# A change to a kernel

A Trainium2 kernel in Tile for eight cores. Each change is traced through the code before it is run; then its result is given, and at the end why.

## The reference

~~~python
import numpy as np
import jax
import jax.numpy as jnp
def _softmax(x, axis=-1):
    return jax.nn.softmax(x, axis=axis)
def _gelu(x):
    return jax.nn.gelu(x, approximate=True)
def _silu(x):
    return jax.nn.silu(x)
def _sigmoid(x):
    return jax.nn.sigmoid(x)
def _layernorm(x, axis=-1, eps=1e-05):
    m = jnp.mean(x, axis=axis, keepdims=True)
    v = jnp.var(x, axis=axis, keepdims=True)
    return (x - m) / jnp.sqrt(v + eps)
def _scatter_add(tgt, idx, src, axis=0):
    return tgt.at[idx].add(src)
def _segment_sum(src, seg, n):
    return jax.ops.segment_sum(src, seg, n)
kernel_name = 'mk_cond_seq_d1_seqx_r4_7206e9'
def setup_float32(seed: int=0):
    np.random.seed(seed)
    _w = jnp.asarray
    def _rec_inputs():
        import jax
        import jax.numpy as jnp
        _rk = jax.random.key(0)
        x = -0.0002928 + 1 * jax.random.normal(jax.random.fold_in(_rk, 1), (16, 256, 256), jnp.float32)
        _lenS = 256 - jax.random.randint(jax.random.fold_in(_rk, 7), (16,), 0, max(1, 256 // 4) + 1, jnp.int32)
        _lenS2 = 256 - jax.random.randint(jax.random.fold_in(_rk, 8), (16,), 0, max(1, 256 // 4) + 1, jnp.int32)
        cond_1024 = 0.000887014 + 1.03683 * jax.random.normal(jax.random.fold_in(_rk, 11), (16, 256), jnp.float32)
        return (x, cond_1024)
    x, cond_1024 = _rec_inputs()
    def _L0_cond_setup():
        import jax, jax.numpy as jnp
        import numpy as np
        B, N, D = (2, 512, 256)
        H, HD = (16, 64)
        E, DD = (8, 1024)
        EPS = 1e-05
        def _ln(x, g, b):
            m = jnp.mean(x, axis=-1, keepdims=True)
            v = jnp.var(x, axis=-1, keepdims=True)
            return (x - m) * jax.lax.rsqrt(v + EPS) * g + b
        key = jax.random.key(0)
        ks = jax.random.split(key, 16)
        s = 0.02
        return {'x': jax.random.normal(ks[0], (B, N, D), jnp.float32), 't': jax.random.normal(ks[1], (B, 1, D), jnp.float32), 'W_ada': jax.random.normal(ks[2], (D, D), jnp.float32) * s, 'b_ada': jnp.zeros((D,), jnp.float32), 'ln1_g': jnp.ones((D,), jnp.float32), 'ln1_b': jnp.zeros((D,), jnp.float32), 'Wqkv': jax.random.normal(ks[3], (3 * H * HD, D), jnp.float32) * s, 'qn_g': jnp.ones((HD,), jnp.float32), 'qn_b': jnp.zeros((HD,), jnp.float32), 'kn_g': jnp.ones((HD,), jnp.float32), 'kn_b': jnp.zeros((HD,), jnp.float32), 'Wout': jax.random.normal(ks[4], (D, H * HD), jnp.float32) * s, 'mlp_g': jnp.ones((D,), jnp.float32), 'mlp_b': jnp.zeros((D,), jnp.float32), 'Wgate': jax.random.normal(ks[5], (E, D), jnp.float32) * s, 'fc1s': jax.random.normal(ks[6], (E, DD, D), jnp.float32) * s, 'b1s': jnp.zeros((E, DD), jnp.float32), 'fc2s': jax.random.normal(ks[7], (E, D, DD), jnp.float32) * s, 'b2s': jnp.zeros((E, D), jnp.float32)}
    _L0_cond_all = _L0_cond_setup()
    _L0_cond_in = {k: v for k, v in _L0_cond_all.items() if k in ('W_ada', 'b_ada', 'ln1_g', 'ln1_b', 'Wqkv', 'qn_g', 'qn_b', 'kn_g', 'kn_b', 'Wout', 'mlp_g', 'mlp_b', 'Wgate', 'fc1s', 'b1s', 'fc2s', 'b2s')}
    del _L0_cond_all
    return {'x': x, 'cond_1024': cond_1024, 'L0_cond_W_ada': _L0_cond_in['W_ada'], 'L0_cond_b_ada': _L0_cond_in['b_ada'], 'L0_cond_ln1_g': _L0_cond_in['ln1_g'], 'L0_cond_ln1_b': _L0_cond_in['ln1_b'], 'L0_cond_Wqkv': _L0_cond_in['Wqkv'], 'L0_cond_qn_g': _L0_cond_in['qn_g'], 'L0_cond_qn_b': _L0_cond_in['qn_b'], 'L0_cond_kn_g': _L0_cond_in['kn_g'], 'L0_cond_kn_b': _L0_cond_in['kn_b'], 'L0_cond_Wout': _L0_cond_in['Wout'], 'L0_cond_mlp_g': _L0_cond_in['mlp_g'], 'L0_cond_mlp_b': _L0_cond_in['mlp_b'], 'L0_cond_Wgate': _L0_cond_in['Wgate'], 'L0_cond_fc1s': _L0_cond_in['fc1s'], 'L0_cond_b1s': _L0_cond_in['b1s'], 'L0_cond_fc2s': _L0_cond_in['fc2s'], 'L0_cond_b2s': _L0_cond_in['b2s']}
def reference_float32(x, cond_1024, L0_cond_W_ada, L0_cond_b_ada, L0_cond_ln1_g, L0_cond_ln1_b, L0_cond_Wqkv, L0_cond_qn_g, L0_cond_qn_b, L0_cond_kn_g, L0_cond_kn_b, L0_cond_Wout, L0_cond_mlp_g, L0_cond_mlp_b, L0_cond_Wgate, L0_cond_fc1s, L0_cond_b1s, L0_cond_fc2s, L0_cond_b2s):
    import jax
    import jax.numpy as jnp
    def _L0_cond_ref(x, t, W_ada, b_ada, ln1_g, ln1_b, Wqkv, qn_g, qn_b, kn_g, kn_b, Wout, mlp_g, mlp_b, Wgate, fc1s, b1s, fc2s, b2s):
        import jax, jax.numpy as jnp
        import numpy as np
        B, N, D = (2, 512, 256)
        H, HD = (16, 64)
        E, DD = (8, 1024)
        EPS = 1e-05
        def _ln(x, g, b):
            m = jnp.mean(x, axis=-1, keepdims=True)
            v = jnp.var(x, axis=-1, keepdims=True)
            return (x - m) * jax.lax.rsqrt(v + EPS) * g + b
        b, n, d = x.shape
        shift = jax.nn.silu(t) @ W_ada.T + b_ada
        h = _ln(x, ln1_g, ln1_b) + shift
        qkv = (h @ Wqkv.T).reshape(b, n, 3, H, HD)
        q = _ln(qkv[:, :, 0].transpose(0, 2, 1, 3), qn_g, qn_b)
        k = _ln(qkv[:, :, 1].transpose(0, 2, 1, 3), kn_g, kn_b)
        v = qkv[:, :, 2].transpose(0, 2, 1, 3)
        scores = jnp.einsum('bhnd,bhmd->bhnm', q, k) / jnp.sqrt(jnp.float32(HD))
        attn = jax.nn.softmax(scores, axis=-1)
        o = jnp.einsum('bhnm,bhmd->bhnd', attn, v)
        o = o.transpose(0, 2, 1, 3).reshape(b, n, H * HD)
        x = x + o @ Wout.T
        tok = x.reshape(-1, d)
        bs = tok.shape[0]
        gate = jax.nn.softmax(tok @ Wgate.T, axis=-1)
        k_cap = bs // E
        vals, idx = jax.lax.top_k(gate.T, k_cap)
        idx_flat = idx.T.reshape(-1)
        w = vals.T
        g = _ln(tok[idx_flat], mlp_g, mlp_b).reshape(k_cap, E, d)
        y = jnp.einsum('ked,ehd->keh', g, fc1s) + b1s
        y = jax.nn.gelu(y, approximate=True)
        y = jnp.einsum('keh,edh->ked', y, fc2s) + b2s
        y = y * w[..., None]
        tok = tok.at[idx_flat].add(y.reshape(-1, d))
        return tok.reshape(x.shape)
    x = _L0_cond_ref(x, cond_1024[:, None, :], L0_cond_W_ada, L0_cond_b_ada, L0_cond_ln1_g, L0_cond_ln1_b, L0_cond_Wqkv, L0_cond_qn_g, L0_cond_qn_b, L0_cond_kn_g, L0_cond_kn_b, L0_cond_Wout, L0_cond_mlp_g, L0_cond_mlp_b, L0_cond_Wgate, L0_cond_fc1s, L0_cond_b1s, L0_cond_fc2s, L0_cond_b2s)
    return x
_drawn_inputs = setup_float32
def setup_float32(seed=0):
    import zlib
    import numpy as np
    out = dict(_drawn_inputs(seed))
    spreads = {'L0_cond_b_ada': (0.0, 0.387),
     'L0_cond_ln1_g': (1.0, 0.6),
     'L0_cond_ln1_b': (0.0, 0.392),
     'L0_cond_qn_g': (1.0, 0.6),
     'L0_cond_qn_b': (0.0, 0.8),
     'L0_cond_kn_g': (1.0, 0.6),
     'L0_cond_kn_b': (0.0, 2.0),
     'L0_cond_mlp_g': (1.0, 0.6),
     'L0_cond_mlp_b': (0.0, 2.0),
     'L0_cond_b1s': (0.0, 0.8),
     'L0_cond_b2s': (0.0, 0.421)}
    factors = {}
    for name, (base, spread) in spreads.items():
        noise = np.random.default_rng([zlib.crc32(name.encode()), seed]).standard_normal(out[name].shape)
        drawn = base * np.exp(spread * noise) if base else spread * noise
        out[name] = jnp.asarray(drawn.astype(out[name].dtype))
    for name, factor in factors.items():
        out[name] = (out[name] * factor).astype(out[name].dtype)
    return out
def setup_inputs():
    return {k: jnp.asarray(v).astype(jnp.bfloat16) for k, v in setup_float32(0).items()}
def reference(**inputs):
    out = reference_float32(**{k: v.astype(jnp.float32) for k, v in inputs.items()})
    return jax.tree.map(lambda v: v.astype(jnp.bfloat16), out)
~~~

## The kernel

This version passes the check below. Parts that the changes do not touch are left out, as marked.

~~~python
import ml_dtypes
import numpy as np
import concourse.bass as bass
import concourse.tile as tile
from concourse import mybir
from concourse.replica_groups import CoreAddress, get_dma_mask_from_physical, logical_to_physical_core_id
from concourse.kernels.custom_comms.mesh import tile_mesh_allgather_device, tile_mesh_alltoall_device
BF = mybir.dt.bfloat16
F32 = mybir.dt.float32
AF = mybir.ActivationFunctionType
ALU = mybir.AluOpType
AX = mybir.AxisListType
ALL = ("core_a", "core_b", "hbm")
GROUPS = [list(range(8))]
def input_shard_spec():
    return {
        "x": (ALL, None, None),
        "cond_1024": (ALL, None),
        "L0_cond_fc1s": (ALL, None, None),
        "L0_cond_fc2s": (ALL, None, None),
    }
I32 = mybir.dt.int32
C0, DC = -0.45, 0.1
NS = 112
HN = 4 * NS
def _vpos(c):
    def jj(c):
        return c % 4 if c < 8 else (c + 2) % 4
    half = jj(c) // 2
    return jj(c), half, [k for k in range(16) if jj(k) // 2 == half].index(c)
def _consts():
# ... lines 32 to 43 left out
    b["iota"] = np.tile(p[None, :].astype(float), (128, 1))
# ... lines 45 to 52 left out
    f["cgrid"] = np.tile((C0 + DC * np.arange(16))[None, :], (128, 1))
# ... lines 54 to 57 left out
def _pack(d, dt):
    offs, arrs, o = {}, [], 0
    for k, v in d.items():
        v2 = v.reshape(v.shape[0], -1)
        offs[k] = (o, v.shape)
        o += v2.shape[1]
        arrs.append(v2)
    return np.ascontiguousarray(np.concatenate(arrs, 1).astype(dt)), offs, o
def _ind():
    ind = np.zeros((8, 8, NS))
    for e in range(8):
        ind[e, e] = 1
    return ind.reshape(8, 8 * NS).astype(ml_dtypes.bfloat16)
def kernel(tc, ins, outs):
    nc = tc.nc
    V, S, P, T, G = nc.vector, nc.scalar, nc.gpsimd, nc.tensor, nc.sync
    I = {k.replace("L0_cond_", ""): v for k, v in ins.items()}
# ... lines 75 to 77 left out
    with ExitStack() as st:
        sb = st.enter_context(tc.tile_pool(name="sb", bufs=1))
        wk = st.enter_context(tc.tile_pool(name="wk", bufs=2))
        s1x = ExitStack()
        s1 = s1x.enter_context(tc.tile_pool(name="s1", bufs=1))
        s0x = ExitStack()
        s0 = s0x.enter_context(tc.tile_pool(name="s0", bufs=1))
        psx = ExitStack()
        ps = psx.enter_context(tc.tile_pool(name="ps", bufs=1, space=bass.MemoryType.PSUM))
        def psA(dt=F32, shape=None, nm="psA"):
            return ps.tile(shape or [128, 1024], dt, name=nm, tag="A", bufs=2)
        def psB(dt=F32, shape=None, nm="psB"):
            return ps.tile(shape or [128, 512], dt, name=nm, tag="B", bufs=3)
        def psC(dt=F32, shape=None, nm="psC"):
            return ps.tile(shape or [128, 512], dt, name=nm, tag="C", bufs=1)
# ... lines 93 to 95 left out
        for d, nm in zip(_consts(), cnames):
            f32 = nm == "cf"
            arr, offs, n = _pack(d, np.float32 if f32 else ml_dtypes.bfloat16)
            t = sb.tile([128, n], F32 if f32 else BF, name=nm)
# ... lines 100 to 104 left out
        K = packs
        def cload(eng, i):
            t, src = loads[i]
            eng.dma_start(out=t[0:src.shape[0]], in_=src[:, :])
        vec = s0.tile([32, 256], BF, name="vec")
        V.memset(vec[:], 0.0)
        vec2 = s0.tile([32, 256], BF, name="vec2")
        V.memset(vec2[:], 0.0)
        dum = sb.tile([128, 512], BF, name="dum")
        V.memset(dum[:], 0.0)
        ind = sb.tile([128, 8, NS], BF, name="ind")
        b1s = sb.tile([128, 1024], BF, name="b1s")
        b2s = sb.tile([128, 256], BF, name="b2s")
        x_sb = sb.tile([128, 4, 256], BF, name="x_sb")
# ... lines 119 to 121 left out
        cnd = sb.tile([2, 256], BF, name="cnd")
        S.dma_start(out=cnd[:], in_=cond[:, :])
# ... lines 124 to 126 left out
        wada = s0.tile([128, 2, 256], BF, name="wada")
        G.dma_start(out=wada[:], in_=I["W_ada"][:, :].rearrange("(c p) d -> p c d", p=128))
        wqkv = s0.tile([128, 24, 256], BF, name="wqkv")
# ... lines 130 to 134 left out
        fc1 = s0.tile([128, 8, 256], BF, name="fc1")
        G.dma_start(out=fc1[:], in_=I["fc1s"][0, :, :].rearrange("(c p) d -> p c d", p=128))
        fc2 = s0.tile([128, 2, 1024], BF, name="fc2")
# ... lines 138 to 142 left out
        wout = s0.tile([128, 2, 1024], BF, name="wout")
        G.dma_start(out=wout[:], in_=I["Wout"][:, :].rearrange("(c p) d -> p c d", p=128))
        wg = sb.tile([8, 256], BF, name="wg")
        G.dma_start(out=wg[:], in_=I["Wgate"][:, :])
        rst = s0.tile([128, 512], BF, name="rst")
# ... lines 148 to 157 left out
        ones = sb.tile([128, 128], BF, name="ones")
        P.memset(ones[:], 1.0)
        onesf = sb.tile([128, 128], F32, name="onesf")
        P.memset(onesf[:], 1.0)
        o512 = sb.tile([128, 128], BF, name="o512")
        P.memset(o512[:], 1.0 / 512)
        iota8 = sb.tile([128, NS, 8], BF, name="iota8")
        P.tensor_copy(iota8[:], K["iota"][:, 0:NS].unsqueeze(2).to_broadcast([128, NS, 8]))
        epsc = sb.tile([128, 1], F32, name="epsc")
        V.memset(epsc[:], 1e-5)
        vsb = s1.tile([128, 4, 16, 65], BF, name="vsb")
        P.memset(vsb[:, :, :, 64:65], 1.0)
        PE_, DVE_, ACT_ = mybir.EngineType.PE, mybir.EngineType.DVE, mybir.EngineType.Activation
        def transp(dst, src):
            k = src.shape[0]
            T.transpose(dst, src, ident[:k, :k])
        def rsqrt_ops(dst, v, n, iters=2):
            w = wk.tile([128, n], F32, name="nr_w", tag="nr_w")
            vh = wk.tile([128, n], F32, name="nr_vh", tag="nr_vh")
            a = wk.tile([128, n], F32, name="nr_a", tag="nr_a")
            y = wk.tile([128, n], I32, name="nr_y", tag="nr_y")
            yf = y[:].bitcast(F32)
            def s_w(): V.tensor_scalar_add(w[:], v, 1e-5)
            def s_y(): V.tensor_scalar(y[:], w[:].bitcast(I32), 1, None, op0=ALU.logical_shift_right)
            def s_vh(): V.tensor_scalar(vh[:], w[:], -0.5, None, op0=ALU.mult)
            def s_y2(): V.tensor_scalar(y[:], y[:], -1.0, float(0x5F3759DF), op0=ALU.mult, op1=ALU.add)
            steps = [s_w, s_y, s_vh, s_y2]
            for it in range(iters):
                def s_1(): V.tensor_mul(a[:], yf, yf)
                def s_2(): V.tensor_mul(a[:], a[:], vh[:])
                def s_3(last=(it == iters - 1)): V.scalar_tensor_tensor(dst if last else yf, in0=a[:], scalar=1.5, in1=yf, op0=ALU.add, op1=ALU.mult)
                steps += [s_1, s_2, s_3]
            return steps
        def rsqrt_nr(dst, v, n):
            for s_ in rsqrt_ops(dst, v, n):
                s_()
        def ln_stats(src, j, stt, mv):
            V.bn_stats(out=stt[:, j, :], in_=src[:, j, :])
            V.bn_aggr(out=mv[:, j, :], in_=stt[:, j, :])
# ... lines 197 to 199 left out
        def warm(n):
            for _ in range(n):
                T.matmul(vs[:], lhsT=dum[:, 0:128], rhs=dum[:], start=True, stop=True)
        warm(7)
        z = s0.tile([128, 4, 256], BF, name="z")
        stt1 = wk.tile([128, 4, 6], F32, name="stt", tag="stt")
        mv1 = wk.tile([128, 4, 2], F32, name="mv", tag="mv")
        rs1 = wk.tile([128, 4], F32, name="rs", tag="rs")
# ... lines 208 to 211 left out
        V.bn_aggr(out=mv1[:, 3, :], in_=stt1[:, 3, :])
        nr = rsqrt_ops(rs1[:], mv1[:, :, 1], 4)
        for s_ in nr[:6]:
            s_()
        sps = psB(BF, [128, 2, 2])
        for kk in range(2):
            transp(sps[:, kk, :], cnd[:, kk * 128:(kk + 1) * 128])
        sg = sb.tile([128, 2, 2], F32, name="sg")
        S.activation(sg[:], sps[:], AF.Exp, scale=-1.0)
        V.tensor_scalar_add(sg[:], sg[:], 1.0)
        nr[6]()
        V.reciprocal(sg[:], sg[:])
        nr[7]()
        wps = psB(BF, [128, 2, 256])
        for c in range(2):
            for kk in range(2):
                transp(wps[:, kk, c * 128:(c + 1) * 128], wada[:, c, kk * 128:(kk + 1) * 128])
        wadaT = s0.tile([128, 2, 256], BF, name="wadaT")
        S.copy(wadaT[:], wps[:])
        vps = psB(BF, [128, 2, 32])
        for kk in range(2):
            transp(vps[:, kk, :], vec[:, kk * 128:(kk + 1) * 128])
        vc = sb.tile([128, 2, 32], F32, name="vc")
        slT = sb.tile([128, 2, 2], BF, name="slT")
        V.tensor_mul(slT[:], sg[:], sps[:])
        nr[8]()
        V.tensor_copy(vc[:], vps[:])
        nr[9]()
        bsum = sb.tile([128, 2, 1], F32, name="bsum")
        V.tensor_add(bsum[:], vc[:, :, 1:2], vc[:, :, 2:3])
        wT = s0.tile([128, 2, 3072], BF, name="wT")
        def centre(c0, engs):
            for kk in range(2):
                tp = psB()
                for c in range(4):
                    T.matmul(tp[:, c * 128:(c + 1) * 128], lhsT=wqkv[:, c0 + c, kk * 128:(kk + 1) * 128], rhs=K["cblk"], start=True, stop=True)
                dst = wT[:, kk, c0 * 128:(c0 + 4) * 128]
                engs[kk](dst, tp[:])
        def x_transp(kk):
            tp = psA(BF, [128, 512])
            for j in range(4):
                transp(tp[:, j * 128:(j + 1) * 128], x_sb[:, j, kk * 128:(kk + 1) * 128])
            S.copy(xT[:, kk, :], tp[:])
        xT = sb.tile([128, 2, 512], BF, name="xT")
# ... lines 256 to 262 left out
        shift = sb.tile([128, 2, 2], F32, name="shift")
# ... lines 264 to 269 left out
        hT = s0.tile([128, 2, 512], BF, name="hT")
        tps_ = []
        for kk in range(2):
# ... lines 273 to 276 left out
        for kk in range(2):
            for b in range(2):
                V.tensor_scalar(hT[:, kk, b * 256:(b + 1) * 256], tps_[kk][:, b * 256:(b + 1) * 256], vc[:, kk, 0:1], shift[:, kk, b:b + 1], op0=ALU.mult, op1=ALU.add)
        qkT = s1.tile([128, 16, 512], BF, name="qkT")
        sqs = {}
        def qk(c):
            qp = psB() if order.index(c) % 3 == 2 else psA(F32, [128, 512])
            for kk in range(2):
                T.matmul(qp[:], lhsT=wT[:, kk, c * 128:(c + 1) * 128], rhs=hT[:, kk, :], start=(kk == 0), stop=(kk == 1))
            S.copy(qkT[:, c, :], qp[:])
            sq = s0.tile([128, 512], BF, name="sq", tag="sq", bufs=7)
            V.tensor_mul(sq[:], qkT[:, c, :], qkT[:, c, :])
            sqs[c] = sq
        def varm(c0):
            for c in range(c0, c0 + 4):
                j = _vpos(c)[0]
                g = c // 4
                T.matmul(vs[32 * j:32 * j + 32, :], lhsT=K["ob"][:, 6 - 2 * g:38 - 2 * g], rhs=sqs.pop(c)[:], start=(c0 == 0), stop=(c0 == 12))
        vT = [None, None]
        def v_transp(kk):
            tp = psB(BF, [128, 1024])
            for c in range(8):
                transp(tp[:, c * 128:(c + 1) * 128], wqkv[:, 16 + c, kk * 128:(kk + 1) * 128])
            V.tensor_copy(wT[:, kk, 2048:3072], tp[:])
        gain = sb.tile([128, 1], F32, name="gain")
        bq = sb.tile([128, 1], F32, name="bq")
        vc2 = sb.tile([128, 2, 32], F32, name="vc2")
# ... lines 304 to 322 left out
        def v_proj(j, eng):
            vp = psA()
            for nn in range(2):
                for kk in range(2):
                    T.matmul(vp[:, nn * 512:(nn + 1) * 512], lhsT=hT[:, kk, j * 128:(j + 1) * 128], rhs=wT[:, kk, 2048 + nn * 512:2048 + (nn + 1) * 512], start=(kk == 0), stop=(kk == 1))
            eng(vsb[:, j, :, 0:64], vp[:].rearrange("p (h d) -> p h d", h=16))
        fcT = s0.tile([128, 4096], BF, name="fcT")
# ... lines 330 to 347 left out
        lnv = s0.tile([128, 512], F32, name="lnv")
        rhi = s0.tile([128, 512], BF, name="rhi")
        S.activation(lnv[:], vs[:], AF.Ln, bias=epsc[:])
        for b in range(2):
            S.activation(lnv[:, b * 256:(b + 1) * 256], lnv[:, b * 256:(b + 1) * 256], AF.Exp, scale=-0.5)
        fc_transp(0, V.tensor_copy)
        fc_transp(1, V.tensor_copy)
# ... lines 355 to 357 left out
        for b in range(2):
            bs = slice(b * 256, (b + 1) * 256)
            V.tensor_copy(rhi[:, bs], lnv[:, bs])
            V.scalar_tensor_tensor(rst[:, bs], in0=rhi[:, bs], scalar=K["mlo"], in1=lnv[:, bs], op0=ALU.mult, op1=ALU.add)
        v_proj(2, S.copy)
        oT = sb.tile([128, 8, 512], BF, name="oT")
        recs = sb.tile([128, 16, 4], F32, name="recs")
        wall = sb.tile([128, 8, 4096], BF, name="wall")
        wgT = sb.tile([128, 2, 8], BF, name="wgT")
        woT = sb.tile([128, 8, 264], BF, name="woT")
        def bcast(c, ts=slice(0, 512)):
            _, half, idx = _vpos(c)
            hs = slice(64 * half, 64 * half + 64)
            bc = psB()
            T.matmul(bc[:, ts], lhsT=K["sel"][hs, idx, :], rhs=rst[hs, ts], start=True, stop=True)
            return bc
        def norm(c, bc, ts=slice(0, 512)):
            if c < 8:
                tmp = s0.tile([128, 512], BF, name="qtmp", tag="qtmp", bufs=3)
                V.scalar_tensor_tensor(tmp[:, ts], in0=qkT[:, c, ts], scalar=gain[:], in1=bc[:, ts], op0=ALU.mult, op1=ALU.mult)
                (V if c < 2 else P).tensor_scalar_add(qkT[:, c, ts], tmp[:, ts], bq[:])
            else:
                V.tensor_mul(qkT[:, c, ts], qkT[:, c, ts], bc[:, ts])
        def scores(u):
            pr, b = u // 2, u % 2
            sp = psA()
            spv = sp[:].rearrange("p (h m n) -> p h m n", h=2, m=2)
            for m in range(2):
                for h in range(2):
                    hp = slice(h * 64, (h + 1) * 64)
                    T.matmul(spv[:, h, m, :], lhsT=qkT[hp, 8 + pr, b * 256 + m * 128:b * 256 + (m + 1) * 128], rhs=qkT[hp, pr, b * 256:(b + 1) * 256], start=True, stop=True)
            pt = s0.tile([128, 2, 2, 256], BF, name="pt", tag="pt", bufs=3)
            S.activation(pt[:].rearrange("p h m n -> p (h m n)"), sp[:], AF.Exp, scale=0.125)
            return pt
        def attend(u, pt):
            pr, b = u // 2, u % 2
            op = psB(F32, [128, 2, 2, 65])
            for n in range(2):
                for h in range(2):
                    for m in range(2):
                        T.matmul(op[:, n, h, :], lhsT=pt[:, h, m, n * 128:(n + 1) * 128], rhs=vsb[:, b * 2 + m, pr * 2 + h, :], start=(m == 0), stop=(m == 1))
            rec = recs[:, u, :].rearrange("p (n h o) -> p n h o", n=2, h=2)
            V.reciprocal(rec, op[:, :, :, 64:65])
            ob = s0.tile([128, 2, 2, 64], BF, name="ob", tag="ob", bufs=3)
            V.tensor_tensor(out=ob[:], in0=op[:, :, :, 0:64], in1=rec.to_broadcast([128, 2, 2, 64]), op=ALU.mult)
            return ob
        def back(u, ob):
            pr, b = u // 2, u % 2
            otp = psC(BF, [128, 256])
            for n in range(2):
                transp(otp[:, n * 128:(n + 1) * 128], ob[:, n, :, :].rearrange("p h d -> p (h d)"))
            (S.copy if u < 9 else V.tensor_copy)(oT[:, pr, b * 256:(b + 1) * 256], otp[:])
        def wo_transp(hh):
            tp = psB(BF, [128, 4, 256])
            for c4 in range(4):
                for dc in range(2):
                    c = hh * 4 + c4
                    transp(tp[:, c4, dc * 128:(dc + 1) * 128], wout[:, dc, c * 128:(c + 1) * 128])
            V.tensor_copy(woT[:, hh * 4:(hh + 1) * 4, 0:256], tp[:])
        def wg_transp():
            gp = psB(BF, [128, 2, 8])
            for kk in range(2):
                transp(gp[:, kk, :], wg[:, kk * 128:(kk + 1) * 128])
            V.tensor_copy(wgT[:], gp[:])
        def wo_gate():
            gps = psB(F32, [128, 8, 8])
            for c in range(8):
                for dc in range(2):
                    T.matmul(gps[:, c, :], lhsT=wout[:, dc, c * 128:(c + 1) * 128], rhs=wgT[:, dc, :], start=(dc == 0), stop=(dc == 1))
            V.tensor_copy(woT[:, :, 256:264], gps[:])
# ... lines 428 to 446 left out
        for u in range(16):
            if 0 < u < 15:
                pts[u + 1] = scores(u + 1)
            if u % 2 == 0 and u // 2 + 2 < 8:
                pr2 = u // 2 + 2
                bk, bq_ = bcast(8 + pr2), bcast(pr2)
                norm(8 + pr2, bk)
            obs[u] = attend(u, pts.pop(u))
            if u:
                back(u - 1, obs.pop(u - 1))
            if u % 2 == 0 and u // 2 + 2 < 8:
                norm(pr2, bq_)
            if u in fill:
                fill[u]()
        back(15, obs.pop(15))
        fm.close()
        x2 = sb.tile([128, 4, 256], F32, name="x2")
        stt2 = sb.tile([128, 4, 6], F32, name="stt2")
        mv2 = sb.tile([128, 4, 2], F32, name="mv2")
        prob = sb.tile([128, 8, 4], F32, name="prob")
        pje = prob[:].rearrange("p e j -> p j e")
        s0x.close()
        s1x.close()
        psx.close()
        s2 = st.enter_context(tc.tile_pool(name="s2", bufs=1, reuse_waits="tile"))
        ps2 = st.enter_context(tc.tile_pool(name="ps2", bufs=1, space=bass.MemoryType.PSUM, reuse_waits="tile"))
        def psH(dt=F32, shape=None, nm="psH"):
            return ps2.tile(shape or [128, 512], dt, name=nm, tag="H", bufs=6)
        def psK(dt=F32, shape=None, nm="psK"):
            return ps2.tile(shape or [128, 512], dt, name=nm, tag="K", bufs=1)
        def psL(dt=F32, shape=None, nm="psL"):
            return ps2.tile(shape or [128, 512], dt, name=nm, tag="L", bufs=1)
        every = s2.tile([128, 7, 4, 256], BF, name="every")
        P.memset(every[:], 0.0)
        vals = nc.dram_tensor("gate_vals", [32, 128], F32)
        man = ExitStack()
        man.enter_context(tc.manual_schedule(engines={PE_, DVE_, ACT_}))
        def idle(n):
            dps = psK(F32, [128, 512])
            for _ in range(n):
                T.matmul(dps[:], lhsT=dum[:, 0:128], rhs=dum[:], start=True, stop=True)
        nmx = sb.tile([128, 4], F32, name="nmx")
        ex = sb.tile([128, 4, 8], F32, name="ex")
        sm = sb.tile([128, 4, 1], F32, name="sm")
        for j in range(4):
            yp = psH(F32, [128, 264])
            for c in range(8):
                T.matmul(yp[:], lhsT=oT[:, c, j * 128:(j + 1) * 128], rhs=woT[:, c, :], start=(c == 0), stop=False)
            for kk in range(2):
                T.matmul(yp[:, 256:264], lhsT=xT[:, kk, j * 128:(j + 1) * 128], rhs=wgT[:, kk, :], start=False, stop=(kk == 1))
            V.tensor_reduce(out=nmx[:, j:j + 1], in_=yp[:, 256:264], axis=AX.X, op=ALU.max, negate=True)
            if j < 3:
                V.tensor_add(x2[:, j, :], yp[:, 0:256], x_sb[:, j, :])
            S.activation(ex[:, j, :], yp[:, 256:264], AF.Exp, bias=nmx[:, j:j + 1], accum_out=sm[:, j, :])
            if j < 3:
                ln_stats(x2, j, stt2, mv2)
            else:
                V.tensor_add(x2[:, j, :], yp[:, 0:256], x_sb[:, j, :])
        S.preload_act_table(AF.Gelu_apprx_tanh)
        V.reciprocal(sm[:], sm[:])
        V.tensor_tensor(out=pje, in0=ex[:], in1=sm[:].to_broadcast([128, 4, 8]), op=ALU.mult)
        rs2 = wk.tile([128, 4], F32, name="rs", tag="rs")
        nr = rsqrt_ops(rs2[:], mv2[:, :, 1], 4)
        pq = sb.tile([128, 2, 8, 4], BF, name="pq")
        V.tensor_scalar_add(pq[:, 0], prob[:], -0.125)
        idle(4)
        ptp = psH(F32, [32, 128])
        T.matmul(ptp[:], lhsT=prob[:].rearrange("p e j -> p (e j)"), rhs=K["identf"], start=True, stop=True)
        probT = sb.tile([32, 128], F32, name="probT")
        V.tensor_mul(pq[:, 1], pq[:, 0], pq[:, 0])
        ln_stats(x2, 3, stt2, mv2)
        nr[0]()
        stp = psH(F32, [128, 16])
        for j in range(4):
            T.matmul(stp[:], lhsT=o512[:], rhs=pq[:, :, :, j].rearrange("p t e -> p (t e)"), start=(j == 0), stop=(j == 3))
        idle(7)
        nr[1]()
        nr[2]()
        m2 = sb.tile([128, 8], F32, name="m2")
        S.activation(m2[:], stp[:, 0:8], AF.Square)
        S.copy(probT[:], ptp[:])
        tile_mesh_alltoall_device(tc, vals[:, :], probT[:], "R (S j) f -> S (R j) f", replica_groups=GROUPS, stream="p")
        vbs = s2.tile([128, 1024], F32, name="vbs")
        vsrc = vals[:, :].flatten().rearrange("(g n) -> g n", g=4).unsqueeze(1).to_broadcast([4, 32, 1024])
        G.dma_start(out=vbs[:], in_=vsrc)
        u1 = sb.tile([128, 8, 4], F32, name="u1")
        V.scalar_tensor_tensor(u1[:], in0=prob[:], scalar=-0.125, in1=stp[:, 0:8].unsqueeze(2).to_broadcast([128, 8, 4]), op0=ALU.add, op1=ALU.subtract)
        nr[3]()
        var = sb.tile([128, 8], F32, name="var")
        V.tensor_sub(var[:], stp[:, 8:16], m2[:])
        nr[4]()
        V.tensor_scalar(var[:], var[:], 1e-14, None, op0=ALU.max)
        nr[5]()
        rdi = sb.tile([128, 8, 1], I32, name="rdi")
        V.tensor_scalar(rdi[:, :, 0], var[:].bitcast(I32), 1, None, op0=ALU.logical_shift_right)
        nr[6]()
        V.tensor_scalar(rdi[:, :, 0], rdi[:, :, 0], -1.0, float(0x5F3759DF), op0=ALU.mult, op1=ALU.add)
        nr[7]()
        V.tensor_tensor(out=u1[:], in0=u1[:], in1=rdi[:].bitcast(F32).to_broadcast([128, 8, 4]), op=ALU.mult)
        nr[8]()
        cmpl = s2.tile([128, 8, 16, 4], BF, name="cmpl")
        V.tensor_tensor(out=cmpl[:], in0=u1[:].unsqueeze(2).to_broadcast([128, 8, 16, 4]), in1=K["cgrid"].unsqueeze(1).unsqueeze(3).to_broadcast([128, 8, 16, 4]), op=ALU.is_ge)
        nr[9]()
        cnp = psH(F32, [128, 8, 16])
        for j in range(4):
            T.matmul(cnp[:], lhsT=ones[:], rhs=cmpl[:, :, :, j], start=(j == 0), stop=(j == 3))
        idle(4)
        nmr = sb.tile([128, 4], F32, name="nmr")
        V.scalar_tensor_tensor(nmr[:], in0=mv2[:, :, 0], scalar=-1.0, in1=rs2[:], op0=ALU.mult, op1=ALU.mult)
        nk = sb.tile([128, 8, 16], F32, name="nk")
        V.tensor_scalar(nk[:], cnp[:], NS + 0.5, DC, op0=ALU.is_gt, op1=ALU.mult)
        nn8 = sb.tile([128, 8, 1], F32, name="nn8")
        V.tensor_reduce(out=nn8[:], in_=nk[:], axis=AX.X, op=ALU.add)
        cand = sb.tile([128, 8, 4], BF, name="cand")
        V.scalar_tensor_tensor(cand[:], in0=nn8[:].to_broadcast([128, 8, 4]), scalar=C0, in1=u1[:], op0=ALU.add, op1=ALU.is_le)
# ... lines 562 to 565 left out
        off = sb.tile([128, 8, 4], F32, name="off")
        V.tensor_scalar(off[:], cand[:], -1000.0, 1000.0, op0=ALU.mult, op1=ALU.add)
        sltb = sb.tile([128, 4, 1, 8], BF, name="sltb")
        V.tensor_tensor(out=sltb[:, :, 0, :].rearrange("p j e -> p e j"), in0=slp[:], in1=off[:], op=ALU.add)
        idle(3)
        zn = s2.tile([128, 4, 256], BF, name="zn")
        for j in range(4):
            S.activation(zn[:, j, :], x2[:, j, :], AF.Identity, scale=rs2[:, j:j + 1], bias=nmr[:, j:j + 1])
        p3 = sb.tile([128, 8, 4, 3], BF, name="p3")
        pr1 = sb.tile([128, 8, 4], F32, name="pr1")
        P.tensor_copy(p3[:, :, :, 0], prob[:])
        P.tensor_sub(pr1[:], prob[:], p3[:, :, :, 0])
        P.tensor_copy(p3[:, :, :, 1], pr1[:])
        P.tensor_sub(p3[:, :, :, 2], pr1[:], p3[:, :, :, 1])
        D = s2.tile([128, 4, NS, 8], BF, name="D")
        gpk = [[psH() for _ in range(2)] for _ in range(2)]
        De = s2.tile([128, 4, 8, NS], BF, name="De")
        def de_copy(j):
            S.copy(De[:, j], D[:, j].rearrange("p s e -> p e s"))
        def gt_evac(nn):
            V.tensor_scalar(gT[:, 0, nn], gpk[nn][0][:, 0:HN], vc2[:, 0, 0:1], vc2[:, 0, 1:2], op0=ALU.mult, op1=ALU.add)
            S.activation(gT[:, 1, nn], gpk[nn][1][:, 0:HN], AF.Identity, scale=vc2[:, 1, 0:1], bias=vc2[:, 1, 1:2])
        gT = s2.tile([128, 2, 2, HN], BF, name="gT")
        for j in range(4):
            V.tensor_tensor(out=D[:, j], in0=iota8[:], in1=sltb[:, j].to_broadcast([128, NS, 8]), op=ALU.is_equal)
            if j < 3:
                de_copy(j)
        for nn in range(2):
            for j in range(4):
                for kk in range(2):
                    T.matmul(gpk[nn][kk][:, 0:HN], lhsT=zn[:, j, kk * 128:(kk + 1) * 128], rhs=D[:, j, :, nn * 4:(nn + 1) * 4].rearrange("p s e -> p e s"), start=(j == 0), stop=(j == 3))
            gt_evac(nn)
            if nn == 0:
                de_copy(3)
        lo0 = sb.tile([128, 1], F32, name="lo0")
        P.memset(lo0[:], 0.0)
        srch = {"thr": K["tv"][:, 0:1], "lo": lo0}
        def search_a(r):
            cnt = s2.tile([128, 1], F32, name="cnt", tag="cnt", bufs=2)
            junk = s2.tile([128, 1024], BF, name="junk", tag="junk", bufs=2)
            V.tensor_scalar(junk[:], vbs[:], srch["thr"], None, op0=ALU.is_ge, op1=ALU.add, accum_out=cnt[:])
            cx = s2.tile([128, 32], F32, name="cx", tag="cx", bufs=2)
            V.tensor_scalar(cx[:], K["k32"], cnt[:], None, op0=ALU.mult)
            base = s2.tile([128, 1], F32, name="base", tag="base", bufs=2)
            V.tensor_scalar_add(base[:], srch["lo"][:], -(32.0 ** -(r + 1)))
            srch["cx"], srch["base"] = cx, base
        def search_b(r):
            step = 32.0 ** -(r + 1)
            tot = psK(F32, [128, 32])
            T.matmul(tot[:], lhsT=onesf[:], rhs=srch["cx"][:], start=True, stop=True)
            nk_ = s2.tile([128, 32], F32, name="nk_", tag="nk_", bufs=2)
            nx = s2.tile([128, 1], F32, name="nx", tag="nx", bufs=2)
            V.tensor_scalar(nk_[:], tot[:], 511.5, None, op0=ALU.is_ge, op1=ALU.add, accum_out=nx[:])
            lo = s2.tile([128, 1], F32, name="lo", tag="lo", bufs=2)
            V.scalar_tensor_tensor(lo[:], in0=nx[:], scalar=step, in1=srch["base"][:], op0=ALU.mult, op1=ALU.add)
            srch["lo"] = lo
            if r < 4:
                thr = s2.tile([128, 1], F32, name="thr", tag="thr", bufs=2)
                V.tensor_add(thr[:], lo[:], K["tv"][:, r + 1:r + 2])
                srch["thr"] = thr[:]
        psl = psL(F32, [128, 8, 3])
        psv = sb.tile([128, 8], F32, name="psv")
        def slot_probs(e0, e1):
            for e in range(e0, e1):
                for j in range(4):
                    T.matmul(psl[0:NS, e, :], lhsT=De[:, j, e, :], rhs=p3[:, e, j, :], start=(j == 0), stop=(j == 3))
        C = s2.tile([128, 8, 512], BF, name="C")
        def c_part(e2):
            tp = psH(BF, [128, 2, 512])
            for ei in range(2):
                for j in range(4):
                    transp(tp[0:NS, ei, j * 128:(j + 1) * 128], De[:, j, e2 * 2 + ei, :])
            return tp
        def c_copy(e2, tp):
            V.tensor_copy(C[0:NS, e2 * 2:e2 * 2 + 2, :], tp[0:NS])
        y1 = s2.tile([128, 8, 2, HN], BF, name="y1")
        f1a = wall[:, :, 0:2048].rearrange("p e (k h) -> p e k h", k=2)
        f2a = wall[:, :, 2048:4096].rearrange("p e (c d) -> p e c d", c=8)
        hps = {}
        def b1_burst(hc0):
            for i in range(4):
                hc, nn = hc0 + i % 2, i // 2
                hps[hc, nn] = psH()
                T.matmul(hps[hc, nn][:, 0:HN], lhsT=b1s[32 * i:32 * i + 32, hc * 128:(hc + 1) * 128], rhs=ind[32 * i:32 * i + 32, nn * 4:(nn + 1) * 4, :].rearrange("p e s -> p (e s)"), start=True, stop=False)
        def fc1_half(hc, nn):
            hp_ = hps[hc, nn]
            for e4 in range(4):
                e = nn * 4 + e4
                for kk in range(2):
                    T.matmul(hp_[:, e4 * NS:(e4 + 1) * NS], lhsT=f1a[:, e, kk, hc * 128:(hc + 1) * 128], rhs=gT[:, kk, nn, e4 * NS:(e4 + 1) * NS], start=False, stop=(kk == 1 and e4 == 3))
            S.activation(y1[:, hc, nn], hp_[:, 0:HN], AF.Gelu_apprx_tanh)
        def fc1_four(hc0):
            b1_burst(hc0)
            for nn in range(2):
                for hc in (hc0, hc0 + 1):
                    fc1_half(hc, nn)
        search_a(0)
        fc1_four(0)
        search_b(0)
        search_a(1)
        slot_probs(0, 4)
        fc1_four(2)
        search_b(1)
        search_a(2)
        slot_probs(4, 8)
        V.tensor_reduce(out=psv[0:NS], in_=psl[0:NS], axis=AX.X, op=ALU.add)
        tp = c_part(0)
        fc1_four(4)
        search_b(2)
        search_a(3)
        c_copy(0, tp)
        tp = c_part(1)
        fc1_four(6)
        search_b(3)
        search_a(4)
        c_copy(1, tp)
        Y = s2.tile([128, 8, 256], BF, name="Y")
        wsl = sb.tile([128, 8], F32, name="wsl")
        yps = {}
        def b2_burst():
            for i in range(4):
                yps[i] = psH(F32, [128, 2, 256])
            for h in range(2):
                for i in range(4):
                    T.matmul(yps[i][0:NS, h, :], lhsT=ind[32 * i:32 * i + 32, 2 * i + h, :], rhs=b2s[32 * i:32 * i + 32, :], start=(h == 0), stop=False)
        def fc2_part(e):
            es = slice((e % 4) * NS, (e % 4 + 1) * NS)
            for hc in range(8):
                T.matmul(yps[e // 2][0:NS, e % 2, :], lhsT=y1[:, hc, e // 4, es], rhs=f2a[:, e, hc, :], start=False, stop=(hc == 7 and e % 2 == 1))
        def y_evac(e2):
            for e in (2 * e2, 2 * e2 + 1):
                if e % 2:
                    V.tensor_scalar(Y[0:NS, e, :], yps[e2][0:NS, 1, :], wsl[0:NS, e:e + 1], None, op0=ALU.mult)
                else:
                    S.activation(Y[0:NS, e, :], yps[e2][0:NS, 0, :], AF.Copy, scale=wsl[0:NS, e:e + 1])
        b2_burst()
        fc2_part(0)
        fc2_part(1)
        search_b(4)
        tmine = sb.tile([1, 1], F32, name="tmine")
        V.tensor_copy(tmine[:], srch["lo"][0:1, :])
        tall = sb.tile([1, 8, 1], F32, name="tall")
        tile_mesh_allgather_device(tc, tall[:], tmine[:], "R p f -> S p R f", replica_groups=GROUPS, stream="t")
        c_copy(2, c_part(2))
        fc2_part(2)
        fc2_part(3)
        c_copy(3, c_part(3))
        fc2_part(4)
        fc2_part(5)
        tps = psK(F32, [128, 8])
        T.matmul(tps[:], lhsT=onesf[0:1, :], rhs=tall[:].rearrange("p r f -> p (r f)"), start=True, stop=True)
        V.tensor_tensor(out=wsl[0:NS], in0=psv[0:NS], in1=tps[0:NS], op=ALU.is_ge)
        V.tensor_mul(wsl[0:NS], wsl[0:NS], psv[0:NS])
        for e2 in range(3):
            y_evac(e2)
        fc2_part(6)
        fc2_part(7)
        y_evac(3)
        ob_ = s2.tile([128, 4, 256], BF, name="ob_")
        ops = [psH(F32, [128, 256]) for _ in range(4)]
        for j in range(4):
            for e in range(4):
                T.matmul(ops[j][:], lhsT=C[0:NS, e, j * 128:(j + 1) * 128], rhs=Y[0:NS, e, :], start=(e == 0), stop=False)
        for j in range(4):
            for e in range(4, 8):
                T.matmul(ops[j][:], lhsT=C[0:NS, e, j * 128:(j + 1) * 128], rhs=Y[0:NS, e, :], start=False, stop=(e == 7))
            V.tensor_add(ob_[:, j, :], ops[j][:], x2[:, j, :])
        man.close()
        ov = out[:, :, :].rearrange("(r b) (p j) d -> p r b (j d)", b=2, j=2)
        with tc.collective(replica_groups=GROUPS, shared_outs=[every[:]], sems=2, stream="o") as cc:
            for arm in tc.SwitchCoreId([mybir.EngineType.Pool], n=128):
                rank = arm.logical % 8
# ... lines 738 to 752 left out
~~~

## The check

Each version is built for the chip and then run in the instruction-level simulator with its race detector on. The run must end, and the outputs must be finite and agree with the reference within bounds. A version can fail by a data race, a semaphore race, a deadlock, NaN or inf, wrong values, a read of memory that it has not written, or a refusal by the build. The simulator fills memory that was never written with NaN and refuses most reads of bytes that still belong to an earlier tile. Tile gives a tile its slot at its first write; tiles of one tag take their slots in the order in which the code first writes them, while other ready work may be reordered; a deadlock over slots is found when the kernel is built.

## Change 1, to the kernel above

~~~diff
--- before.py
+++ after.py
@@ -221,7 +221,7 @@
         V.tensor_scalar_add(sg[:], sg[:], 1.0)
         nr[6]()
         V.reciprocal(sg[:], sg[:])
-        nr[7]()
+        nr[3]()
         wps = psB(BF, [128, 2, 256])
         for c in range(2):
             for kk in range(2):
@@ -234,7 +234,7 @@
         vc = sb.tile([128, 2, 32], F32, name="vc")
         slT = sb.tile([128, 2, 2], BF, name="slT")
         V.tensor_mul(slT[:], sg[:], sps[:])
-        nr[8]()
+        nr[4]()
         V.tensor_copy(vc[:], vps[:])
         nr[9]()
         bsum = sb.tile([128, 2, 1], F32, name="bsum")
@@ -360,6 +360,28 @@
             V.tensor_copy(rhi[:, bs], lnv[:, bs])
             V.scalar_tensor_tensor(rst[:, bs], in0=rhi[:, bs], scalar=K["mlo"], in1=lnv[:, bs], op0=ALU.mult, op1=ALU.add)
         v_proj(2, S.copy)
+        x2 = sb.tile([128, 4, 256], F32, name="x2")
+        stt2 = sb.tile([128, 4, 6], F32, name="stt2")
+        mv2 = sb.tile([128, 4, 2], F32, name="mv2")
+        prob = sb.tile([128, 8, 4], F32, name="prob")
+        pje = prob[:].rearrange("p e j -> p j e")
+        nmx = sb.tile([128, 4], F32, name="nmx")
+        ex = sb.tile([128, 4, 8], F32, name="ex")
+        sm = sb.tile([128, 4, 1], F32, name="sm")
+        def out_proj(j, pool):
+            yp = pool(F32, [128, 264])
+            for c in range(8):
+                T.matmul(yp[:], lhsT=oT[:, c, j * 128:(j + 1) * 128], rhs=woT[:, c, :], start=(c == 0), stop=False)
+            for kk in range(2):
+                T.matmul(yp[:, 256:264], lhsT=xT[:, kk, j * 128:(j + 1) * 128], rhs=wgT[:, kk, :], start=False, stop=(kk == 1))
+            return yp
+        def gate(j, yp):
+            V.tensor_reduce(out=nmx[:, j:j + 1], in_=yp[:, 256:264], axis=AX.X, op=ALU.max, negate=True)
+            if j < 3:
+                V.tensor_add(x2[:, j, :], yp[:, 0:256], x_sb[:, j, :])
+            S.activation(ex[:, j, :], yp[:, 256:264], AF.Exp, bias=nmx[:, j:j + 1], accum_out=sm[:, j, :])
+            if j < 3:
+                ln_stats(x2, j, stt2, mv2)
         oT = sb.tile([128, 8, 512], BF, name="oT")
         recs = sb.tile([128, 16, 4], F32, name="recs")
         wall = sb.tile([128, 8, 4096], BF, name="wall")
@@ -458,13 +480,12 @@
                 norm(pr2, bq_)
             if u in fill:
                 fill[u]()
+        yp0 = out_proj(0, psB)
         back(15, obs.pop(15))
+        yp1 = out_proj(1, psB)
+        gate(0, yp0)
+        gate(1, yp1)
         fm.close()
-        x2 = sb.tile([128, 4, 256], F32, name="x2")
-        stt2 = sb.tile([128, 4, 6], F32, name="stt2")
-        mv2 = sb.tile([128, 4, 2], F32, name="mv2")
-        prob = sb.tile([128, 8, 4], F32, name="prob")
-        pje = prob[:].rearrange("p e j -> p j e")
         s0x.close()
         s1x.close()
         psx.close()
@@ -485,23 +506,10 @@
             dps = psK(F32, [128, 512])
             for _ in range(n):
                 T.matmul(dps[:], lhsT=dum[:, 0:128], rhs=dum[:], start=True, stop=True)
-        nmx = sb.tile([128, 4], F32, name="nmx")
-        ex = sb.tile([128, 4, 8], F32, name="ex")
-        sm = sb.tile([128, 4, 1], F32, name="sm")
-        for j in range(4):
-            yp = psH(F32, [128, 264])
-            for c in range(8):
-                T.matmul(yp[:], lhsT=oT[:, c, j * 128:(j + 1) * 128], rhs=woT[:, c, :], start=(c == 0), stop=False)
-            for kk in range(2):
-                T.matmul(yp[:, 256:264], lhsT=xT[:, kk, j * 128:(j + 1) * 128], rhs=wgT[:, kk, :], start=False, stop=(kk == 1))
-            V.tensor_reduce(out=nmx[:, j:j + 1], in_=yp[:, 256:264], axis=AX.X, op=ALU.max, negate=True)
-            if j < 3:
-                V.tensor_add(x2[:, j, :], yp[:, 0:256], x_sb[:, j, :])
-            S.activation(ex[:, j, :], yp[:, 256:264], AF.Exp, bias=nmx[:, j:j + 1], accum_out=sm[:, j, :])
-            if j < 3:
-                ln_stats(x2, j, stt2, mv2)
-            else:
-                V.tensor_add(x2[:, j, :], yp[:, 0:256], x_sb[:, j, :])
+        yp2 = out_proj(2, psH)
+        gate(2, yp2)
+        yp = out_proj(3, psH)
+        gate(3, yp)
         S.preload_act_table(AF.Gelu_apprx_tanh)
         V.reciprocal(sm[:], sm[:])
         V.tensor_tensor(out=pje, in0=ex[:], in1=sm[:].to_broadcast([128, 4, 8]), op=ALU.mult)
@@ -514,14 +522,12 @@
         T.matmul(ptp[:], lhsT=prob[:].rearrange("p e j -> p (e j)"), rhs=K["identf"], start=True, stop=True)
         probT = sb.tile([32, 128], F32, name="probT")
         V.tensor_mul(pq[:, 1], pq[:, 0], pq[:, 0])
-        ln_stats(x2, 3, stt2, mv2)
-        nr[0]()
+        V.tensor_add(x2[:, 3, :], yp[:, 0:256], x_sb[:, 3, :])
+        V.bn_stats(out=stt2[:, 3, :], in_=x2[:, 3, :])
         stp = psH(F32, [128, 16])
         for j in range(4):
             T.matmul(stp[:], lhsT=o512[:], rhs=pq[:, :, :, j].rearrange("p t e -> p (t e)"), start=(j == 0), stop=(j == 3))
         idle(7)
-        nr[1]()
-        nr[2]()
         m2 = sb.tile([128, 8], F32, name="m2")
         S.activation(m2[:], stp[:, 0:8], AF.Square)
         S.copy(probT[:], ptp[:])
@@ -531,22 +537,22 @@
         G.dma_start(out=vbs[:], in_=vsrc)
         u1 = sb.tile([128, 8, 4], F32, name="u1")
         V.scalar_tensor_tensor(u1[:], in0=prob[:], scalar=-0.125, in1=stp[:, 0:8].unsqueeze(2).to_broadcast([128, 8, 4]), op0=ALU.add, op1=ALU.subtract)
-        nr[3]()
+        V.bn_aggr(out=mv2[:, 3, :], in_=stt2[:, 3, :])
         var = sb.tile([128, 8], F32, name="var")
         V.tensor_sub(var[:], stp[:, 8:16], m2[:])
-        nr[4]()
-        V.tensor_scalar(var[:], var[:], 1e-14, None, op0=ALU.max)
-        nr[5]()
+        nr[0]()
         rdi = sb.tile([128, 8, 1], I32, name="rdi")
         V.tensor_scalar(rdi[:, :, 0], var[:].bitcast(I32), 1, None, op0=ALU.logical_shift_right)
-        nr[6]()
+        nr[1]()
+        nr[2]()
         V.tensor_scalar(rdi[:, :, 0], rdi[:, :, 0], -1.0, float(0x5F3759DF), op0=ALU.mult, op1=ALU.add)
-        nr[7]()
+        nr[3]()
         V.tensor_tensor(out=u1[:], in0=u1[:], in1=rdi[:].bitcast(F32).to_broadcast([128, 8, 4]), op=ALU.mult)
-        nr[8]()
+        nr[4]()
         cmpl = s2.tile([128, 8, 16, 4], BF, name="cmpl")
         V.tensor_tensor(out=cmpl[:], in0=u1[:].unsqueeze(2).to_broadcast([128, 8, 16, 4]), in1=K["cgrid"].unsqueeze(1).unsqueeze(3).to_broadcast([128, 8, 16, 4]), op=ALU.is_ge)
-        nr[9]()
+        for s_ in nr[5:]:
+            s_()
         cnp = psH(F32, [128, 8, 16])
         for j in range(4):
             T.matmul(cnp[:], lhsT=ones[:], rhs=cmpl[:, :, :, j], start=(j == 0), stop=(j == 3))
@@ -585,18 +591,6 @@
         def gt_evac(nn):
             V.tensor_scalar(gT[:, 0, nn], gpk[nn][0][:, 0:HN], vc2[:, 0, 0:1], vc2[:, 0, 1:2], op0=ALU.mult, op1=ALU.add)
             S.activation(gT[:, 1, nn], gpk[nn][1][:, 0:HN], AF.Identity, scale=vc2[:, 1, 0:1], bias=vc2[:, 1, 1:2])
-        gT = s2.tile([128, 2, 2, HN], BF, name="gT")
-        for j in range(4):
-            V.tensor_tensor(out=D[:, j], in0=iota8[:], in1=sltb[:, j].to_broadcast([128, NS, 8]), op=ALU.is_equal)
-            if j < 3:
-                de_copy(j)
-        for nn in range(2):
-            for j in range(4):
-                for kk in range(2):
-                    T.matmul(gpk[nn][kk][:, 0:HN], lhsT=zn[:, j, kk * 128:(kk + 1) * 128], rhs=D[:, j, :, nn * 4:(nn + 1) * 4].rearrange("p s e -> p e s"), start=(j == 0), stop=(j == 3))
-            gt_evac(nn)
-            if nn == 0:
-                de_copy(3)
         lo0 = sb.tile([128, 1], F32, name="lo0")
         P.memset(lo0[:], 0.0)
         srch = {"thr": K["tv"][:, 0:1], "lo": lo0}
@@ -623,6 +617,19 @@
                 thr = s2.tile([128, 1], F32, name="thr", tag="thr", bufs=2)
                 V.tensor_add(thr[:], lo[:], K["tv"][:, r + 1:r + 2])
                 srch["thr"] = thr[:]
+        gT = s2.tile([128, 2, 2, HN], BF, name="gT")
+        for j in range(4):
+            V.tensor_tensor(out=D[:, j], in0=iota8[:], in1=sltb[:, j].to_broadcast([128, NS, 8]), op=ALU.is_equal)
+            if j < 3:
+                de_copy(j)
+        for nn in range(2):
+            for j in range(4):
+                for kk in range(2):
+                    T.matmul(gpk[nn][kk][:, 0:HN], lhsT=zn[:, j, kk * 128:(kk + 1) * 128], rhs=D[:, j, :, nn * 4:(nn + 1) * 4].rearrange("p s e -> p e s"), start=(j == 0), stop=(j == 3))
+            gt_evac(nn)
+            if nn == 0:
+                de_copy(3)
+                search_a(0)
         psl = psL(F32, [128, 8, 3])
         psv = sb.tile([128, 8], F32, name="psv")
         def slot_probs(e0, e1):
@@ -659,26 +666,6 @@
             for nn in range(2):
                 for hc in (hc0, hc0 + 1):
                     fc1_half(hc, nn)
-        search_a(0)
-        fc1_four(0)
-        search_b(0)
-        search_a(1)
-        slot_probs(0, 4)
-        fc1_four(2)
-        search_b(1)
-        search_a(2)
-        slot_probs(4, 8)
-        V.tensor_reduce(out=psv[0:NS], in_=psl[0:NS], axis=AX.X, op=ALU.add)
-        tp = c_part(0)
-        fc1_four(4)
-        search_b(2)
-        search_a(3)
-        c_copy(0, tp)
-        tp = c_part(1)
-        fc1_four(6)
-        search_b(3)
-        search_a(4)
-        c_copy(1, tp)
         Y = s2.tile([128, 8, 256], BF, name="Y")
         wsl = sb.tile([128, 8], F32, name="wsl")
         yps = {}
@@ -698,37 +685,77 @@
                     V.tensor_scalar(Y[0:NS, e, :], yps[e2][0:NS, 1, :], wsl[0:NS, e:e + 1], None, op0=ALU.mult)
                 else:
                     S.activation(Y[0:NS, e, :], yps[e2][0:NS, 0, :], AF.Copy, scale=wsl[0:NS, e:e + 1])
-        b2_burst()
-        fc2_part(0)
-        fc2_part(1)
-        search_b(4)
-        tmine = sb.tile([1, 1], F32, name="tmine")
-        V.tensor_copy(tmine[:], srch["lo"][0:1, :])
-        tall = sb.tile([1, 8, 1], F32, name="tall")
-        tile_mesh_allgather_device(tc, tall[:], tmine[:], "R p f -> S p R f", replica_groups=GROUPS, stream="t")
-        c_copy(2, c_part(2))
-        fc2_part(2)
-        fc2_part(3)
-        c_copy(3, c_part(3))
-        fc2_part(4)
-        fc2_part(5)
-        tps = psK(F32, [128, 8])
-        T.matmul(tps[:], lhsT=onesf[0:1, :], rhs=tall[:].rearrange("p r f -> p (r f)"), start=True, stop=True)
-        V.tensor_tensor(out=wsl[0:NS], in0=psv[0:NS], in1=tps[0:NS], op=ALU.is_ge)
-        V.tensor_mul(wsl[0:NS], wsl[0:NS], psv[0:NS])
-        for e2 in range(3):
-            y_evac(e2)
-        fc2_part(6)
-        fc2_part(7)
-        y_evac(3)
+        ops = []
+        def ops_first():
+            for j in range(4):
+                ops.append(psH(F32, [128, 256]))
+                combine(j, range(4))
+        def combine(j, es):
+            for e in es:
+                T.matmul(ops[j][:], lhsT=C[0:NS, e, j * 128:(j + 1) * 128], rhs=Y[0:NS, e, :], start=(e == 0), stop=(e == 7))
+        def psum_prob():
+            V.tensor_reduce(out=psv[0:NS], in_=psl[0:NS], axis=AX.X, op=ALU.add)
+        steps = []
+        for g in (0, 2, 4, 6):
+            steps.append((400, lambda g=g: b1_burst(g)))
+            for nn in range(2):
+                for hc in (g, g + 1):
+                    steps.append((456, lambda hc=hc, nn=nn: fc1_half(hc, nn)))
+            if g < 4:
+                steps.append((450, lambda g=g: slot_probs(g * 2, g * 2 + 4)))
+            if g == 2:
+                steps.append((0, psum_prob))
+            if g > 2:
+                steps.append((530, lambda g=g: c_copy(g // 2 - 2, c_part(g // 2 - 2))))
+        steps.append((400, b2_burst))
+        for e in range(8):
+            steps.append((1048, lambda e=e: fc2_part(e)))
+            if e in (0, 2):
+                steps.append((530, lambda e=e: c_copy(2 + e // 2, c_part(2 + e // 2))))
+        thr_at = [None]
+        def thr_gather():
+            tmine = sb.tile([1, 1], F32, name="tmine")
+            V.tensor_copy(tmine[:], srch["lo"][0:1, :])
+            tall = sb.tile([1, 8, 1], F32, name="tall")
+            tile_mesh_allgather_device(tc, tall[:], tmine[:], "R p f -> S p R f", replica_groups=GROUPS, stream="t")
+            return tall
+        def weights(tall):
+            tps = psK(F32, [128, 8])
+            T.matmul(tps[:], lhsT=onesf[0:1, :], rhs=tall[:].rearrange("p r f -> p (r f)"), start=True, stop=True)
+            V.tensor_tensor(out=wsl[0:NS], in0=psv[0:NS], in1=tps[0:NS], op=ALU.is_ge)
+            V.tensor_mul(wsl[0:NS], wsl[0:NS], psv[0:NS])
+        now, due, rnd, tall, evd = 0, 600, 0, None, 0
+        n2 = 0
+        for dur, fn in steps:
+            if rnd < 5 and now >= due:
+                search_b(rnd)
+                if rnd < 4:
+                    search_a(rnd + 1)
+                else:
+                    tall = thr_gather()
+                rnd += 1
+                due = now + 2400
+                thr_due = now + 5200
+            fn()
+            now += dur
+            if dur == 1048:
+                n2 += 1
+            if rnd == 5 and now >= thr_due and evd == 0 and n2 >= 2:
+                weights(tall)
+                evd = 1
+                y_evac(0)
+            while evd and 2 * evd + 2 <= n2:
+                y_evac(evd)
+                evd += 1
+                if evd == 2:
+                    pass
+            if n2 == 6 and dur == 1048:
+                ops_first()
         ob_ = s2.tile([128, 4, 256], BF, name="ob_")
-        ops = [psH(F32, [128, 256]) for _ in range(4)]
         for j in range(4):
-            for e in range(4):
-                T.matmul(ops[j][:], lhsT=C[0:NS, e, j * 128:(j + 1) * 128], rhs=Y[0:NS, e, :], start=(e == 0), stop=False)
+            combine(j, range(4, 7))
         for j in range(4):
-            for e in range(4, 8):
-                T.matmul(ops[j][:], lhsT=C[0:NS, e, j * 128:(j + 1) * 128], rhs=Y[0:NS, e, :], start=False, stop=(e == 7))
+            combine(j, [7])
             V.tensor_add(ob_[:, j, :], ops[j][:], x2[:, j, :])
         man.close()
         ov = out[:, :, :].rearrange("(r b) (p j) d -> p r b (j d)", b=2, j=2)
~~~

### Trace

1. The hunks in the diff's order.
   - Hunk 1: the first rsqrt chain calls `nr[3]()` where it called `nr[7]()` (tiles `nr_y`, `nr_a`, `rs1`).
   - Hunk 2: the same chain calls `nr[4]()` where it called `nr[8]()`.
   - Hunk 3: `x2`, `stt2`, `mv2`, `prob`, `nmx`, `ex`, `sm` are declared earlier, and `out_proj` and `gate` are defined.
   - Hunk 4: row blocks 0 and 1 of the output projection move into tag B; block 0 is placed before `back(15)`.
   - Hunk 5: blocks 2 and 3 stay on tag H.
   - Hunks 6 and 7: the `x2` add and statistics of block 3 are spread out, the second rsqrt chain is re-placed, and the 1e-14 clamp on `var` is removed.
   - Hunks 8 and 9: the `D`/`gT` loops move below the search functions, with `search_a(0)` inside.
   - Hunks 10 and 11: the expert phase becomes a `steps` list with a clock that places search, threshold gather, `y_evac` and `ops_first`.

2. Hunks 1 and 2. `rsqrt_ops` with `iters=2` returns ten steps: 0 `s_w`, 1 `s_y`, 2 `s_vh`, 3 `s_y2`, then 4-6 and 7-9 as `s_1`, `s_2`, `s_3`. The first chain now runs 0,1,2,3,4,5 (`nr[:6]`), 6, 3, 4, 9. Does the sequence still give an inverse square root?
   - After step 6, `yf` is the seed after one Newton iteration. For a row of variance near 1, `yf` is about 1.0 and its bits are about 0x3F800000 = 1065353216.
   - Step 3 is `V.tensor_scalar(y[:], y[:], -1.0, float(0x5F3759DF), op0=ALU.mult, op1=ALU.add)`. It reads the refined `y` as an integer: 1597463007 - 1065353216 = 532109791, or 0x1FB759DF. As fp32 that is about 7.8e-20.
   - Step 4 sets `a = yf*yf`, about 6e-39. Step 8, which multiplied by `vh`, is gone.
   - Step 9 was built with `last=True` and writes `rs1 = (a + 1.5) * yf`, about 1.2e-19.

   The correct value is about 1. The error occurs for all 4 columns and 128 partitions, on every core and every schedule, since these are dependent DVE operations on the same tiles. The chain is therefore broken.

3. Does anything later repair `rs1`? In the printed lines no other instruction writes it. The lines that form `z` and fill `tps_` are left out (264 to 269, 273 to 276), so the exact read of `rs1` is not printed. The reference needs `(x - m) * rsqrt(v + EPS)` at this place, and `rs1` is the only tile holding that factor. `hT` is `tps_ * vc[:, kk, 0:1] + shift`, so with normalised rows near 1e-19 it reduces to `shift`, the same for all 256 tokens of a batch.

4. Can the error hide behind the later layer norms or the residual?
   - The q and k norms take a variance over the head dimension, which stays nonzero through `shift`. No division by zero or NaN arises. All keys of a batch become equal, so the softmax becomes uniform.
   - In the reference, q after gain exp(0.6 n) and bias 0.8 n has a mean square near 2.7, and the varying part of k near 2.05. The scores then have a spread near sqrt(64 * 2.7 * 2.05) / 8 = 2.35, a peaked softmax.
   - v has a token-dependent size near 0.02 * 16 * 1.43 = 0.46. A peaked average keeps perhaps 0.3, and `Wout` (0.02 over 1024 inputs) gives near 0.64 * 0.3, about 0.2 per element of `x2`, against values near 1.
   - The gates, the selected tokens and the expert inputs move with it.

   This is a large finite error, not rounding.

5. Hunks 3 and 4. Is `oT` complete for the early blocks? Blocks 0 and 1 read tokens 0 to 255, batch 0, written by `back(u)` with even u; the last is u = 14, called in iteration 15. `back(15)` writes `oT[:, 7, 256:512]`, which neither block reads. Tag B has three slots; `yp0` and `yp1` take two at 264 * 4 = 1056 bytes, inside one 2 KiB bank. `wgT` and `woT` come from fill functions whose placement is partly left out.

6. Hunks 5 to 7. `yp` of block 3 stays live until `V.tensor_add(x2[:, 3, :], ...)`. Tag H then holds `yp2`, `yp`, `ptp` and soon `stp` of six slots, so nothing is starved. The order is `bn_stats`, `bn_aggr`, `nr[0]`, 1, 2, 3, 4, then 5 to 9: the second chain is intact and `mv2[:, 3]` is written before `nr[0]`. Without the clamp, `var` for probabilities spread near 0.04 is near 1.6e-3, positive and far above 1e-14.

7. Hunks 8 and 9. `search_a(0)` needs `vbs`, loaded from `vals` after the all-to-all, which depends on `probT` only. `lo0` has its memset above. No cycle through `gT` appears.

8. Hunks 10 and 11, run by hand. Each of the first two groups lasts 400 + 4 * 456 + 450 = 2674.
   - `search_b(0)` comes at 856, the next at 3530, 6204 and 8958.
   - `b2_burst` ends at 11256, just below due 11358, so `search_b(4)` and `thr_gather` come at 12304, with `thr_due` 17504.
   - After `fc2_part(4)` the clock is 17556 with `n2` = 5: `weights`, `y_evac(0)`, `y_evac(1)`.
   - After `fc2_part(5)`, `n2` = 6: `y_evac(2)`, then `ops_first`. After `fc2_part(7)`, `y_evac(3)`.

   `ops_first` reads Y for experts 0 to 3, already evacuated, and C from `c_copy(0)` and `c_copy(1)`. It needs four H slots while `yps[3]` stays open; the other `yps` and both transposed tiles have been read in earlier code. `combine` covers e 0-3, 4-6 and 7 exactly once, with one start and one stop.

9. Weighing. Steps 5 to 8 show no race, slot cycle or unwritten read in the printed lines. Step 2 is certain on every schedule: the first layer norm's scale is replaced by about 1e-19, finite throughout, and step 4 puts the damage near 0.2 per element before routing changes. The forecast is that the run ends with finite but wrong values.

Verdict before the run: it gives wrong values (chance of passing: 3 in 100).

### Result

The version gave wrong values.

~~~text
AssertionError: relative error 1.077385e-01 > 2e-2
assert 0.10773845000841592 < 0.02
~~~

## Trying a fix

Step 2 found it. The message's relative error 1.077385e-01 against the bound 2e-2 is what its `rs1` near 1.2e-19 leads to: finite output, wrong values. The first chain needs `nr[7]()` and `nr[8]()` back; the second chain's own order is complete.

~~~diff
--- before.py
+++ after.py
@@ -222,5 +222,5 @@
         nr[6]()
         V.reciprocal(sg[:], sg[:])
-        nr[3]()
+        nr[7]()
         wps = psB(BF, [128, 2, 256])
         for c in range(2):
@@ -235,5 +235,5 @@
         slT = sb.tile([128, 2, 2], BF, name="slT")
         V.tensor_mul(slT[:], sg[:], sps[:])
-        nr[4]()
+        nr[8]()
         V.tensor_copy(vc[:], vps[:])
         nr[9]()
~~~

The first chain again runs steps 0 to 9 once each, so `rs1` holds the inverse square root after two Newton iterations. The patch adds no tile and no instruction. What remains is a second fault hidden by the wrong values: the removed clamp on `var`, the early output blocks, or the clocked order of the expert phase. The trace's counts for H slots and for `combine` came out whole, so a pass is likely. Chance of passing: 92 in 100.

The patched version passed the check.

The run confirms that the first chain's two indices were the fault under this check; the patched version was not run on a chip. The patch cures it and gives up nothing of the change's moves, since `nr[3]()` and `nr[4]()` never belonged there. The two hunks were tested only together. The pass covers the removed clamp on `var` for these inputs only, not for a `var` near 0.

## Why change 1 failed

The rule comes from the code of `rsqrt_ops`: the seed steps 0 to 3 run once, and each Newton iteration needs its three steps in order. Before the change the first chain ran 0 to 9 once each, which kept the seed formula away from refined bits and the product with `vh` in both iterations.

Nothing here depends on the schedule or on timing between engines: these are the instructions as written, so a chip should compute a scale that is wrong in the same way (not run).

The trace in hindsight. The forecast was right, and step 2 decided it by running the ten-entry list by hand. Step 6 says "Tag H then holds `yp2`, `yp`, `ptp` and soon `stp`", but `yp2` has had its last readers in `gate(2, yp2)` before `ptp` is written, so it need not be live; the conclusion stands. Step 4's "about 0.2 per element" is a rough guess, and the message's relative error is not a measurement of it. Step 3 rests on left-out lines for the read of `rs1`, and step 5 leaves the placement of the `wgT` and `woT` fills open. The patched version keeps all the other hunks, so the removed clamp, the early row blocks and the step list's clock pass this check on its inputs.

To carry over. When a change re-places calls into a list of numbered steps, write out the full executed index sequence for each chain and check that every step runs once, after the steps whose results it reads and before those results are overwritten, since two chains sharing the name `nr` make an edit to the wrong one easy.
